# Routing step of the fused attention and mixture-of-experts kernel: the PSUM tile for its prefix sums and totals, where its stages pause, and how many shared-expert blocks run before the routed ones

A Trainium2 kernel in Tile, reviewed for correctness before it was run.

## The reference

~~~python
import numpy as np
import jax
import jax.numpy as jnp
def _softmax(x, axis=-1):
    return jax.nn.softmax(x, axis=axis)
def _gelu(x):
    return jax.nn.gelu(x, approximate=True)
def _silu(x):
    return jax.nn.silu(x)
def _sigmoid(x):
    return jax.nn.sigmoid(x)
def _layernorm(x, axis=-1, eps=1e-05):
    m = jnp.mean(x, axis=axis, keepdims=True)
    v = jnp.var(x, axis=axis, keepdims=True)
    return (x - m) / jnp.sqrt(v + eps)
def _scatter_add(tgt, idx, src, axis=0):
    return tgt.at[idx].add(src)
def _segment_sum(src, seg, n):
    return jax.ops.segment_sum(src, seg, n)
kernel_name = 'mk_prb_d1_jaxref_r8_bfec6f'
def setup_inputs(seed: int=0):
    np.random.seed(seed)
    _w = jnp.asarray
    def _L0_attn_setup():
        import jax, jax.numpy as jnp
        import numpy as np
        HEAD_NUM = 16
        NEG_BIG = 1000000.0
        key = jax.random.key(seed)
        ks = jax.random.split(key, 5)
        E = 128
        B, S = (1, 512)
        x = jax.random.normal(ks[0], (B, S, E), dtype=jnp.float32)
        W1 = jax.random.normal(ks[1], (E, 3 * E), dtype=jnp.float32) * (1.0 / np.sqrt(E))
        b1 = jax.random.normal(ks[2], (3 * E,), dtype=jnp.float32) * 0.02
        Wp = jax.random.normal(ks[3], (E, E), dtype=jnp.float32) * (1.0 / np.sqrt(E))
        bp = jax.random.normal(ks[4], (E,), dtype=jnp.float32) * 0.02
        return {'x': x, 'W1': W1, 'b1': b1, 'Wp': Wp, 'bp': bp}
    _L0_attn_in = _L0_attn_setup()
    def _L0_ffn_setup():
        import jax, jax.numpy as jnp
        import numpy as np
        TOP_K = 2
        def _ffn(x, gw, uw, dw):
            return jax.nn.silu(x @ gw.T) * (x @ uw.T) @ dw.T
        key = jax.random.key(seed)
        ks = jax.random.split(key, 8)
        w = lambda k, shape: jax.random.normal(k, shape, jnp.float32) * 0.02
        return dict(x=jax.random.normal(ks[0], (4, 256, 128), jnp.float32), gate_w=w(ks[1], (8, 128)), expert_gate=w(ks[2], (8, 352, 128)), expert_up=w(ks[3], (8, 352, 128)), expert_down=w(ks[4], (8, 128, 352)), shared_gate=w(ks[5], (352, 128)), shared_up=w(ks[6], (352, 128)), shared_down=w(ks[7], (128, 352)))
    _L0_ffn_in = _L0_ffn_setup()
    _d = {'L0_attn_x': _L0_attn_in['x'], 'L0_attn_W1': _L0_attn_in['W1'], 'L0_attn_b1': _L0_attn_in['b1'], 'L0_attn_Wp': _L0_attn_in['Wp'], 'L0_attn_bp': _L0_attn_in['bp'], 'L0_ffn_gate_w': _L0_ffn_in['gate_w'], 'L0_ffn_expert_gate': _L0_ffn_in['expert_gate'], 'L0_ffn_expert_up': _L0_ffn_in['expert_up'], 'L0_ffn_expert_down': _L0_ffn_in['expert_down'], 'L0_ffn_shared_gate': _L0_ffn_in['shared_gate'], 'L0_ffn_shared_up': _L0_ffn_in['shared_up'], 'L0_ffn_shared_down': _L0_ffn_in['shared_down']}
    _x0 = _d['L0_attn_x']
    _d['L0_attn_x'] = jax.random.normal(jax.random.fold_in(jax.random.key(seed), 1), (8, 512, 128), dtype=_x0.dtype)
    del _x0
    return _d
def reference(L0_attn_x, L0_attn_W1, L0_attn_b1, L0_attn_Wp, L0_attn_bp, L0_ffn_gate_w, L0_ffn_expert_gate, L0_ffn_expert_up, L0_ffn_expert_down, L0_ffn_shared_gate, L0_ffn_shared_up, L0_ffn_shared_down):
    def _L0_attn_ref(x, W1, b1, Wp, bp):
        import jax, jax.numpy as jnp
        import numpy as np
        HEAD_NUM = 16
        NEG_BIG = 1000000.0
        B, S, E = x.shape
        H = HEAD_NUM
        d = E // H
        dk = jnp.asarray(d, x.dtype) ** 0.5
        h = x @ W1 + b1
        h = jnp.swapaxes(h.reshape(B, S, H, 3 * d), 1, 2)
        q, k, v = (h[..., :d], h[..., d:2 * d], h[..., 2 * d:])
        w = jnp.einsum('bhqd,bhkd->bhqk', q, k) / dk
        mask = jnp.tril(jnp.ones((S, S), dtype=x.dtype))
        w = jax.nn.softmax(w * mask - (1.0 - mask) * NEG_BIG, axis=-1)
        a = jnp.einsum('bhqk,bhkd->bhqd', w, v)
        a = jnp.swapaxes(a, 1, 2).reshape(B, S, E)
        return a @ Wp + bp
    def _L0_ffn_ref(x, gate_w, expert_gate, expert_up, expert_down, shared_gate, shared_up, shared_down):
        import jax, jax.numpy as jnp
        import numpy as np
        TOP_K = 2
        def _ffn(x, gw, uw, dw):
            return jax.nn.silu(x @ gw.T) * (x @ uw.T) @ dw.T
        B, S, H = x.shape
        xf = x.reshape(-1, H)
        T = xf.shape[0]
        E = expert_gate.shape[0]
        shared = _ffn(xf, shared_gate, shared_up, shared_down)
        logits = xf @ gate_w.T
        probs = jax.nn.softmax(logits, axis=-1)
        topw, topi = jax.lax.top_k(probs, TOP_K)
        topw = topw / (topw.sum(-1, keepdims=True) + 1e-20)
        comb = jnp.zeros((T, E), xf.dtype).at[jnp.arange(T)[:, None], topi].add(topw)
        def body(acc, ws):
            gw, uw, dw, wcol = ws
            return (acc + _ffn(xf, gw, uw, dw) * wcol[:, None], None)
        routed, _ = jax.lax.scan(body, jnp.zeros_like(xf), (expert_gate, expert_up, expert_down, comb.T))
        return (shared + routed).reshape(B, S, H)
    x = L0_attn_x
    xn = _layernorm(x, axis=-1)
    x = x + _L0_attn_ref(xn, L0_attn_W1, L0_attn_b1, L0_attn_Wp, L0_attn_bp) + _L0_ffn_ref(xn, L0_ffn_gate_w, L0_ffn_expert_gate, L0_ffn_expert_up, L0_ffn_expert_down, L0_ffn_shared_gate, L0_ffn_shared_up, L0_ffn_shared_down)
    return x
_drawn_inputs = setup_inputs
def setup_inputs(seed=0):
    import zlib
    import numpy as np
    out = dict(_drawn_inputs(seed))
    spreads = {}
    factors = {'L0_attn_b1': 17.328,
     'L0_attn_bp': 15.961,
     'L0_ffn_gate_w': 8.0,
     'L0_ffn_expert_gate': 8.0,
     'L0_ffn_expert_up': 8.0,
     'L0_ffn_expert_down': 8.0,
     'L0_ffn_shared_gate': 5.959,
     'L0_ffn_shared_up': 5.908,
     'L0_ffn_shared_down': 5.937}
    for name, (base, spread) in spreads.items():
        noise = np.random.default_rng([zlib.crc32(name.encode()), seed]).standard_normal(out[name].shape)
        drawn = base * np.exp(spread * noise) if base else spread * noise
        out[name] = jnp.asarray(drawn.astype(out[name].dtype))
    for name, factor in factors.items():
        out[name] = (out[name] * factor).astype(out[name].dtype)
    return out
~~~

## The kernel before

This version passed the check below.

~~~python
import struct
from contextlib import ExitStack
from functools import partial
import concourse.bass as bass
import concourse.tile as tile
from concourse import mybir
from concourse.bass import ds, ts
from concourse.masks import make_identity
from concourse._compat import with_exitstack
F32 = mybir.dt.float32
I32 = mybir.dt.int32
BF16 = mybir.dt.bfloat16
AF = mybir.ActivationFunctionType
ALU = mybir.AluOpType
AX = mybir.AxisListType
PSUM = bass.MemoryType.PSUM
PE = mybir.EngineType.PE
SP = mybir.EngineType.SP
DVE = mybir.EngineType.DVE
ACT = mybir.EngineType.Activation
DRAM = bass.MemoryType.DRAM
SYNC = mybir.DependencyInfo(mybir.DependencyClass.Sync, mybir.DependencyReason.DATA)
P = 128
B, S, E = 8, 512, 128
H, D = 16, 8
NC = S // P
NT = B * NC
NG = H // 4
HH = H // 2
NU = 3
NV = 2
AHEAD = 8
EARLY = 9
NE = 8
FF = 352
NF = 3
FP = NF * P
TOPK = 2
NP = TOPK * NT * P
BLK = P
MB = 2
PAIR = MB * BLK
NB = (NP // BLK + NE - 1 + MB - 1) // MB * MB
LAG = 3
EPS = 1e-5
MASKED = -1e30
PAIR_OF_ONES = struct.unpack("<f", b"\x80\x3f\x80\x3f")[0]
QK = 9 * D
@with_exitstack
def attn_moe_kernel(
    ctx: ExitStack,
    tc: tile.TileContext,
    x: bass.AP,
    w1q: bass.AP,
    w1k: bass.AP,
    bq: bass.AP,
    bk: bass.AP,
    w1v: bass.AP,
    bv: bass.AP,
    wp: bass.AP,
    bp: bass.AP,
    gate_w: bass.AP,
    w_exp: bass.AP,
    out: bass.AP,
):
    nc = tc.nc
    const = ctx.enter_context(tc.tile_pool(name="const", bufs=1))
    ctx.enter_context(tc.manual_schedule(engines={PE, DVE, ACT, SP}))
    eps_sb = const.tile([P, 1], F32, name="eps_sb")
    nc.vector.memset(eps_sb, EPS)
    x_sb = const.tile([P, NT, E], F32, name="x_sb")
    w1q_sb = const.tile([E, P], F32, name="w1q_sb")
    w1k_sb = const.tile([E, P], F32, name="w1k_sb")
    bq_sb = const.tile([P, 1], F32, name="bq_sb")
    bk_sb = const.tile([P, 1], F32, name="bk_sb")
    w1v_sb = const.tile([E, H * D], F32, name="w1v_sb")
    bv_sb = const.tile([P, H, D], F32, name="bv_sb")
    gate_sb = const.tile([E, NE], F32, name="gate_sb")
    ws_sb = const.tile([P, 3 * FP], F32, name="ws_sb")
    wp_sb = const.tile([E, E], F32, name="wp_sb")
    bp_sb = const.tile([P, E], F32, name="bp_sb")
    def load_x(b):
        nc.sync.dma_start(x_sb[:, ts(b, NC), :], x[b].rearrange("(c p) e -> p c e", p=P))
    root = const.tile([P, 1], F32, name="root")
    nc.scalar.activation(root, eps_sb, AF.Sqrt)
    load_x(0)
    nc.sync.dma_start(w1q_sb, w1q)
    nc.sync.dma_start(w1k_sb, w1k)
    nc.scalar.dma_start(gate_sb, gate_w)
    nc.scalar.dma_start(bq_sb, bq)
    nc.scalar.dma_start(bk_sb, bk)
    nc.scalar.dma_start(w1v_sb, w1v)
    load_x(1)
    nc.sync.dma_start(bv_sb.rearrange("p h d -> p (h d)"), bv.to_broadcast([P, H * D]))
    for b in range(2, B):
        load_x(b)
    nc.sync.dma_start(ws_sb, w_exp[NE])
    ident = const.tile([P, P], F32, name="ident")
    make_identity(nc, ident)
    v_ext = []
    for i in range(NV):
        t = const.tile([P, NC, H, 32], F32, name=f"v_ext{i}")
        v_ext.append(t)
    qs, ks = [], []
    for i in range(NU):
        q = const.tile([P, HH, S], BF16, name=f"qs{i}")
        k = const.tile([P, HH, S], BF16, name=f"ks{i}")
        qs.append(q)
        ks.append(k)
    nc.gpsimd.memset(ks[0][64:96].rearrange("p h s -> p (h s)").bitcast(F32), PAIR_OF_ONES)
    for t in v_ext:
        nc.gpsimd.memset(t, 0.0)
        nc.gpsimd.memset(t[:, :, :, D : D + 1], 1.0)
    mask_q = const.tile([P, P], BF16, name="mask_q")
    mask_k = const.tile([P, P], BF16, name="mask_k")
    for m, sign in ((mask_q, 1), (mask_k, -1)):
        nc.gpsimd.memset(m, 0.0)
        nc.gpsimd.affine_select(
            out=m, in_=m, pattern=[[-sign, P]], compare_op=ALU.is_ge, fill=MASKED,
            base=0, channel_multiplier=sign,
        )
    ident16 = const.tile([P, P], BF16, name="ident16")
    nc.scalar.copy(ident16, ident)
    ones16 = const.tile([P, P], BF16, name="ones16")
    nc.gpsimd.memset(ones16, 1.0)
    before = const.tile([P, P], BF16, name="before")
    nc.gpsimd.affine_select(
        out=before, in_=ones16, pattern=[[1, P]], compare_op=ALU.is_gt, fill=0.0,
        base=0, channel_multiplier=-1,
    )
    count_i = const.tile([P, NB], I32, name="count_i")
    nc.gpsimd.iota(count_i, pattern=[[1, NB]], base=0, channel_multiplier=0)
    rank = const.tile([P, NE], F32, name="rank")
    for e in range(NE):
        nc.vector.memset(rank[:, e : e + 1], float(NE - e))
    upto = const.tile([P, NE, NE], F32, name="upto")
    nc.gpsimd.memset(upto, 1.0)
    nc.gpsimd.affine_select(
        out=upto, in_=upto, pattern=[[1, NE], [-1, NE]], compare_op=ALU.is_ge, fill=0.0,
        base=0, channel_multiplier=0,
    )
    xnT = const.tile([E, NT * P], F32, name="xnT")
    rows_attT = const.tile([P, NT * P], F32, name="rows_attT")
    rows = rows_attT.rearrange("p (t e) -> p t e", e=E)
    attT = rows_attT
    weight = const.tile([P, TOPK, NT], F32, name="weight")
    slot = const.tile([P, TOPK, NT], I32, name="slot")
    expert = const.tile([P, NB], I32, name="expert")
    dram1 = ctx.enter_context(tc.tile_pool(name="dram1", bufs=1, space=DRAM))
    slots = dram1.tile([NB * BLK, E], F32, name="slots")
    results = dram1.tile([NB * BLK, E], F32, name="results")
    def pool(name, bufs, **kw):
        return ctx.enter_context(tc.tile_pool(name=name, bufs=bufs, **kw))
    dram = pool("scratch", 2, space=DRAM)
    qk = pool("qk", 1)
    at = pool("at", 2)
    pr = pool("prob", 4)
    hid = pool("hid", 2)
    res = pool("res", 3)
    w_ps = pool("w_ps", 1, space=PSUM)
    m_ps = pool("m_ps", 1, space=PSUM)
    av_ps = pool("av_ps", 1, space=PSUM)
    gu_ps = pool("gu_ps", 1, space=PSUM)
    mi_ps = pool("mi_ps", 2, space=PSUM)
    def misc(shape, name, dtype=F32):
        return mi_ps.tile(shape, dtype, tag="mi", name=name)
    a_sb, in_dram, parts_of = {}, {}, {}
    def project_qk(b, i):
        if i == 0:
            p_new = qk.tile([P, 2, 3, S], BF16, name="parts")
            r_new = qk.tile([P, 2, S], F32, name="rest")
            parts_of[b] = p_new, r_new
        parts, rest = parts_of[b]
        w, bias = ((w1q_sb, bq_sb), (w1k_sb, bk_sb))[i]
        ps = misc([P, S], "qk_ps")
        nc.tensor.matmul(ps, lhsT=w, rhs=xnT[:, ts(b, S)], start=True, stop=True)
        nc.scalar.activation(parts[:, i, 0, :], ps, AF.Identity, bias=bias)
        nc.vector.scalar_tensor_tensor(
            rest[:, i, :], ps, bias, parts[:, i, 0, :], ALU.add, ALU.subtract
        )
    def split_qk(b, i):
        parts, rest = parts_of[b]
        nc.scalar.copy(parts[:, i, 1, :], rest[:, i, :])
        nc.vector.tensor_tensor(parts[:, i, 2, :], rest[:, i, :], parts[:, i, 1, :], ALU.subtract)
        if i == 0:
            dq = dram.tile([3, D * H, S], BF16, name="dq")
            nc.sync.dma_start(dq.rearrange("p m s -> m p s"), parts[:, 0])
            in_dram[b] = (dq.rearrange("p (d h) s -> (p d) h s", h=H),)
        else:
            dk = dram.tile([5, D * H, S], BF16, name="dk")
            nc.sync.dma_start(dk[:3].rearrange("p m s -> m p s"), parts[:, 1])
            nc.sync.dma_start(dk[3:].rearrange("p m s -> m p s"), parts[:, 1, :2])
            in_dram[b] += (dk.rearrange("p (d h) s -> (p d) h s", h=H),)
    def project_v(b):
        ps = misc([P, NC, H, D], "v_ps")
        for c in range(NC):
            nc.tensor.matmul(
                ps[:, c].rearrange("p h d -> p (h d)"),
                lhsT=xnT[:, ts(b * NC + c, P)], rhs=w1v_sb, start=True, stop=True,
            )
        nc.vector.tensor_tensor(
            v_ext[b % NV][:, :, :, :D], ps,
            bv_sb.unsqueeze(1).to_broadcast([P, NC, H, D]), ALU.add,
        )
    def fetch(u):
        b, half = divmod(u, 2)
        heads = ds(half * HH, HH)
        rows_q, rows_k = in_dram[b]
        for r in range(3):
            at_ = slice(24 * r, 24 * r + 24)
            nc.sync.dma_start(qs[u % NU][at_], rows_q[:, heads])
            d = nc.sync.dma_start(ks[u % NU][at_], rows_k[8 * r : 8 * r + 24, heads])
        return d.ins
    def scores(out_, n, jj, i, queries):
        u, h = n // 2 % NU, n % 2 * 4 + jj
        q, k = qs[u][:, h, :], ks[u][:, h, :]
        if queries:
            lhsT, rhs = q[:QK, ts(i, P)], k[:QK, : (i + 1) * P]
        else:
            lhsT, rhs = k[: QK + 3, ts(i, P)], q[: QK + 3, i * P :]
        nc.tensor.matmul(out_, lhsT=lhsT, rhs=rhs, start=True, stop=False)
    def masked(out_, m):
        nc.tensor.matmul(out_, lhsT=ident16, rhs=m, start=False, stop=True)
    TILES = [("wide", 0), ("wide", 2), ("mixed", 0), ("mixed", 2), ("half", 0)]
    NTILES = len(TILES)
    def fill(n, kind, j, queries):
        ps = (m_ps if queries else w_ps).tile([P, 2, S], F32, name="sc" if queries else "scT")
        m = mask_q if queries else mask_k
        by_width = {(i + 1) * P if queries else S - i * P: i for i in range(NC)}
        def diagonal(w):
            return w - P if queries else 0
        for t in range(2):
            if kind == "half":
                for u in range(2):
                    scores(ps[:, t, ts(u, 2 * P)], n, 2 * t + u, by_width[2 * P], queries)
                    at_ = u * 2 * P + diagonal(2 * P)
                    masked(ps[:, t, at_ : at_ + P], m)
                continue
            at_ = 0
            for w in (S,) if kind == "wide" else (3 * P, P):
                scores(ps[:, t, at_ : at_ + w], n, j + t, by_width[w], queries)
                d = at_ + diagonal(w)
                masked(ps[:, t, d : d + P], m)
                at_ += w
        return ps
    row_max = {}
    def maxima(n, kind, j):
        ps = fill(n, kind, j, True)
        if (kind, j) == TILES[0]:
            m_new = at.tile([P, 4, NC], F32, name="row_max")
            row_max[n] = m_new
        m = row_max[n]
        if kind == "wide":
            found = [(ps, m[:, j : j + 2, 3])]
        elif kind == "mixed":
            found = [
                (ps[:, :, : 3 * P], m[:, j : j + 2, 2]),
                (ps[:, :, 3 * P :], m[:, j : j + 2, 0]),
            ]
        else:
            found = [(ps.rearrange("p t (u k) -> p (t u) k", u=2), m[:, :, 1])]
        for x_, out_ in found:
            nc.vector.tensor_reduce(out_, x_, AX.X, ALU.max)
    def shift_parts(n):
        m = row_max.pop(n).rearrange("p j c -> p (j c)")
        parts = at.tile([P, 3, 16], BF16, name="m_parts")
        rest = at.tile([P, 16], F32, name="m_rest")
        nc.vector.scalar_tensor_tensor(parts[:, 0], m, -2.0, m, ALU.mult, ALU.add)
        nc.vector.scalar_tensor_tensor(rest, m, -1.0, parts[:, 0], ALU.mult, ALU.subtract)
        nc.vector.scalar_tensor_tensor(parts[:, 1], rest, 2.0, rest, ALU.mult, ALU.subtract)
        nc.vector.tensor_tensor(parts[:, 2], rest, parts[:, 1], ALU.subtract)
        return parts
    def shift(n, parts):
        ps = misc([48, P], "mT_ps", BF16)
        nc.tensor.transpose(ps, parts.rearrange("p r m -> p (r m)"), ident16)
        mT = at.tile([48, P], BF16, name="mT")
        nc.vector.tensor_copy(mT, ps)
        for r in range(3):
            nc.sync.dma_start(
                qs[n // 2 % NU][QK + r : QK + r + 1, ts(n % 2, 4), :].rearrange(
                    "o h (c s) -> o (h c) s", s=P
                ),
                mT[ts(r, 16)],
            )
    def weigh(n, kind, j):
        ps = fill(n, kind, j, False)
        pT = pr.tile([P, 2, S], F32, name="pT")
        nc.scalar.activation(pT, ps, AF.Exp, scale=D**-0.5)
        return pT
    def attend(n, tiles, av):
        b, g = divmod(n, NG)
        def add(jj, c, weights):
            nc.tensor.matmul(
                av[32 * jj : 32 * jj + 32, c * P :], lhsT=v_ext[b % NV][:, c, 4 * g + jj, :],
                rhs=weights, start=(c == 0), stop=(c == NC - 1), skip_group_check=True,
            )
        heads = [(j + t, pT[:, t]) for _, j, pT in reversed(tiles) for t in range(2)]
        kind = tiles[0][0]
        if kind == "wide":
            for jj, w in heads:
                add(jj, 0, w)
        elif kind == "mixed":
            for jj, w in heads:
                add(jj, 1, w[:, : 3 * P])
            for jj, w in heads:
                add(jj, 3, w[:, 3 * P :])
        else:
            for t, w in heads:
                for u in range(2):
                    add(2 * t + u, 2, w[:, ts(u, 2 * P)])
    group_sums = {}
    def evacuate(n, av):
        o_sb = at.tile([P, S], F32, name="o_sb")
        nc.scalar.copy(o_sb, av)
        group_sums[n] = o_sb
    def divide(n):
        b, g = divmod(n, NG)
        o_sb = group_sums.pop(n)
        ot = misc([P, NC, 4, 32], "ot")
        for c in range(NC):
            nc.tensor.transpose(ot[:, c].rearrange("p j s -> p (j s)"), o_sb[:, ts(c, P)], ident)
        rden = at.tile([P, NC, 4, 1], F32, name="rden")
        nc.vector.reciprocal(rden, ot[:, :, :, D : D + 1])
        if g == 0:
            a_new = at.tile([P, NC, E], F32, name="a_new")
            a_sb[b] = a_new
        nc.vector.tensor_tensor(
            a_sb[b][:, :, ts(g, 4 * D)].rearrange("p c (j d) -> p c j d", d=D),
            ot[:, :, :, :D], rden.to_broadcast([P, NC, 4, D]), ALU.mult,
        )
    def turn(b):
        ps = misc([E, S], "aT_ps")
        for c in range(NC):
            nc.tensor.transpose(ps[:, ts(c, P)], a_sb[b][:, c, :], ident)
        nc.scalar.copy(attT[:, ts(b, S)], ps)
    def offset(b):
        xb = x_sb[:, ts(b, NC), :]
        with tc.issue_after(sent[-1]):
            nc.gpsimd.tensor_tensor(xb, xb, bp_sb.unsqueeze(1).to_broadcast([P, NC, E]), ALU.add)
    def join(b):
        ps = misc([P, NC, E], "p_ps")
        for c in range(NC):
            nc.tensor.matmul(
                ps[:, c], lhsT=attT[:, ts(b * NC + c, P)], rhs=wp_sb, start=True, stop=True
            )
        xb = x_sb[:, ts(b, NC), :]
        nc.vector.tensor_tensor(xb, ps, xb, ALU.add)
    stream = [("shared", j) for j in range(EARLY)]
    stream += [("routed", j) for j in range(NB // MB)]
    stream += [("shared", j) for j in range(EARLY, NT // MB)]
    weights, held, turned, hidden = {}, {}, {}, {}
    later_pools = {}
    sent, stored = [], []
    def load_weights(k, c):
        if k >= len(stream) or stream[k][0] == "shared":
            return
        j = MB * stream[k][1] + c
        e = nc.sync.value_load(expert[0:1, j : j + 1], min_val=0, max_val=NE - 1)
        w = later_pools["wexp"].tile([P, 3 * FP], F32, name="w")
        nc.sync.dma_start(w, w_exp[ds(e, 1)].rearrange("o p f -> p (o f)"))
        weights.setdefault(k, []).append(w)
    def load_slots(k):
        if k >= len(stream) or stream[k][0] == "shared":
            return
        j = stream[k][1]
        s = later_pools["inp"].tile([P, MB, E], F32, name="s")
        d = nc.sync.dma_start(s, slots[ts(j, PAIR)].rearrange("(c p) e -> p c e", p=P))
        for i in sent:
            tc.add_manual_dep(d.ins, i.name, SYNC, reason="any pair may be in this block")
        held[k] = s
    def turn_slots(k):
        kind, j = stream[k]
        if kind == "shared":
            turned[k] = [ws_sb], xnT[:, ts(j, PAIR)]
            return
        s = held.pop(k)
        ps = misc([E, PAIR], "s_ps")
        for c in range(MB):
            nc.tensor.transpose(ps[:, ts(c, P)], s[:, c, :], ident)
        sT = later_pools["inp"].tile([E, PAIR], F32, name="sT")
        nc.scalar.copy(sT, ps)
        turned[k] = weights[k], sT
    def chunk(k, f):
        w, sT = turned[k]
        if f == 0:
            h_new = hid.tile([P, NF, PAIR], F32, name="h")
            hidden[k] = h_new
        h = hidden[k]
        gu = gu_ps.tile([P, 2, PAIR], F32, name="gu")
        for i in range(2):
            for c in range(len(w)):
                part = ts(c, PAIR // len(w))
                nc.tensor.matmul(
                    gu[:, i, part], lhsT=w[c][:, ds(i * FP + f * P, P)], rhs=sT[:, part],
                    start=True, stop=True,
                )
        th = res.tile([P, PAIR], F32, name="th")
        nc.scalar.activation(th, gu[:, 0], AF.Tanh, scale=0.5)
        nc.vector.scalar_tensor_tensor(th, th, 1.0, gu[:, 0], ALU.add, ALU.mult)
        nc.vector.tensor_tensor(h[:, f], gu[:, 1], th, ALU.mult)
    def down(k):
        kind, j = stream[k]
        w, _ = turned.pop(k)
        h = hidden.pop(k)
        y = misc([P, MB, E], "y")
        for c in range(MB):
            for f in range(NF):
                nc.tensor.matmul(
                    y[:, c], lhsT=h[:, f, ts(c, P)],
                    rhs=w[c % len(w)][:, ds(2 * FP + f * P, P)],
                    start=(f == 0), stop=(f == NF - 1),
                )
        if kind == "routed":
            o = res.tile([P, MB, E], F32, name="o")
            nc.scalar.copy(o, y)
            nc.scalar.dma_start(results[ts(j, PAIR)].rearrange("(c p) e -> p c e", p=P), o)
            stored.append(j)
            return
        xb = x_sb[:, ts(j, MB), :]
        nc.vector.scalar_tensor_tensor(xb, y, 0.5, xb, ALU.mult, ALU.add)
    def experts():
        turn_slots(0)
        for k in range(len(stream)):
            yield partial(chunk, k, 0), [partial(down, k - 1)] if k else []
            for c in range(MB):
                load_weights(k + 2, c)
            if k + 1 == EARLY:
                load_slots(k + 1)
            if k >= EARLY:
                load_slots(k + 2)
            yield partial(chunk, k, 1), [partial(turn_slots, k + 1)] if k + 1 < len(stream) else []
            if k + 1 == EARLY:
                load_slots(k + 2)
            yield partial(chunk, k, 2), []
        yield None, [partial(down, len(stream) - 1)]
    def send(i, t):
        d = nc.gpsimd.indirect_dma_start(
            slots, bass.IndirectOffsetOnAxis(ap=slot[:, i, t : t + 1], axis=0), rows[:, t, :], None,
        )
        if sent:
            tc.declare_no_dep(d.ins, group="sends", reason="no two pairs share a slot")
        tc.add_to_no_dep_group("sends", d.ins)
        sent.append(d.ins)
    got = {}
    def collect(t, i):
        r = later_pools["got"].tile([P, E], F32, name="r")
        nc.gpsimd.indirect_dma_start(
            r, None, results, bass.IndirectOffsetOnAxis(ap=slot[:, i, t : t + 1], axis=0)
        )
        got[t, i] = r
    def add_up(t, i):
        nc.vector.scalar_tensor_tensor(
            x_sb[:, t, :], got.pop((t, i)), weight[:, i, t : t + 1], x_sb[:, t, :],
            ALU.mult, ALU.add,
        )
    beside = experts()
    aside = []
    late = []
    total_steps = B * NG * NTILES
    ready = {}
    def due(step, f):
        ready.setdefault(step, []).append(f)
    def look(t):
        n, i = divmod(t, NTILES)
        maxima(n, *TILES[i])
        if i == NTILES - 1:
            parts = shift_parts(n)
            due(t - AHEAD + 1, partial(shift, n, parts))
    def side(step, most):
        for f in ready.pop(step, []):
            f()
        for _ in range(most):
            if aside:
                aside.pop(0)()
    def extra():
        do, more = next(beside, (None, []))
        if do is not None:
            do()
        aside.extend(more)
    early = ExitStack()
    ro = early.enter_context(tc.tile_pool(name="router", bufs=1))
    ln = early.enter_context(tc.tile_pool(name="ln", bufs=3))
    count = ro.tile([P, NB], F32, name="count")
    nc.gpsimd.tensor_copy(count, count_i)
    logits = ro.tile([P, NT, NE], F32, name="logits")
    zeros = ro.tile([P, 1, E], F32, name="zeros")
    nc.gpsimd.memset(zeros, 0.0)
    none = ro.tile([P, NT, NE], BF16, name="none")
    nc.vector.memset(none, 0.0)
    mv = ro.tile([P, NT, 2], F32, name="mv")
    rstd = ro.tile([P, NT], F32, name="rstd")
    less = ro.tile([P, NT], F32, name="less")
    def clear(behind):
        step = 12
        for at_ in range(0, NB, step):
            d = nc.gpsimd.dma_start(
                slots[at_ * P : (at_ + step) * P].rearrange("(c p) e -> p c e", p=P),
                zeros.to_broadcast([P, step, E]),
            )
            tc.add_manual_dep(d.ins, behind.name, SYNC, reason="the queues are theirs till then")
    def measure(t0, t1):
        for t in range(t0, t1):
            stats = ln.tile([P, 6], F32, name="stats")
            nc.vector.bn_stats(stats, x_sb[:, t, :])
            nc.vector.bn_aggr(mv[:, t, :], stats)
    def scale(b0, b1):
        these = slice(b0 * NC, b1 * NC)
        std = ln.tile([P, (b1 - b0) * NC], F32, name=f"std{b0}", bufs=1)
        nc.scalar.activation(std, mv[:, these, 1], AF.Sqrt, bias=eps_sb)
        nc.vector.reciprocal(rstd[:, these], std)
        nc.vector.scalar_tensor_tensor(
            less[:, these], mv[:, these, 0], -1.0, rstd[:, these], ALU.mult, ALU.mult
        )
    def norm(b):
        tp = misc([E, S], "tp")
        for c in range(NC):
            t = b * NC + c
            if c % 2:
                nc.scalar.activation(
                    rows[:, t, :], x_sb[:, t, :], AF.Identity,
                    bias=less[:, t : t + 1], scale=rstd[:, t : t + 1],
                )
            else:
                nc.vector.scalar_tensor_tensor(
                    rows[:, t, :], x_sb[:, t, :], rstd[:, t : t + 1],
                    less[:, t : t + 1].to_broadcast([P, E]), ALU.mult, ALU.add,
                )
            nc.tensor.transpose(tp[:, ts(c, P)], rows[:, t, :], ident)
        nc.scalar.copy(xnT[:, ts(b, S)], tp)
    def gate(b):
        lg = misc([P, NC, NE], "lg")
        for c in range(NC):
            nc.tensor.matmul(
                lg[:, c, :], lhsT=xnT[:, ts(b * NC + c, P)], rhs=gate_sb, start=True, stop=True
            )
        nc.scalar.copy(logits[:, ts(b, NC), :], lg)
    def spread(v):
        return v.unsqueeze(2).to_broadcast([P, NT, NE])
    def route():
        rank_b = rank.unsqueeze(1).to_broadcast([P, NT, NE])
        lmax = ro.tile([P, NT], F32, name="lmax")
        nc.vector.tensor_reduce(lmax, logits, AX.X, ALU.max)
        left = logits
        hots, tops = [], [lmax]
        for i in range(TOPK):
            if i:
                rest = ro.tile([P, NT, NE], F32, name="rest")
                nc.vector.scalar_tensor_tensor(rest, hots[0], MASKED, logits, ALU.mult, ALU.add)
                left = rest
                top = ro.tile([P, NT], F32, name=f"top{i}")
                nc.vector.tensor_reduce(top, left, AX.X, ALU.max)
                tops.append(top)
                yield
            cand = ro.tile([P, NT, NE], F32, name=f"cand{i}")
            nc.vector.tensor_tensor(cand, left, spread(tops[i]), ALU.is_equal)
            nc.vector.tensor_tensor(cand, cand, rank_b, ALU.mult)
            if not i:
                yield
            first = ro.tile([P, NT], F32, name=f"first{i}")
            nc.vector.tensor_reduce(first, cand, AX.X, ALU.max)
            hot = ro.tile([P, NT, NE], F32, name=f"hot{i}")
            nc.vector.tensor_tensor(hot, cand, spread(first), ALU.is_equal)
            hots.append(hot)
        both = ro.tile([P, NT, NE], BF16, name="both")
        nc.vector.tensor_tensor(both, hots[0], hots[1], ALU.add)
        yield
        mine = ro.tile([P, NE], F32, name="mine")
        nc.vector.tensor_reduce(mine, both.rearrange("p t e -> p e t"), AX.X, ALU.add)
        mine16 = ro.tile([P, NE], BF16, name="mine16")
        nc.vector.tensor_copy(mine16, mine)
        place = misc([P, NT, NE], "place")
        nc.tensor.matmul(place, lhsT=before, rhs=none, start=True, stop=False)
        for t in range(NT - 1):
            nc.tensor.matmul(
                place[:, t + 1 :], lhsT=ones16,
                rhs=both[:, t : t + 1].to_broadcast([P, NT - 1 - t, NE]),
                start=False, stop=False, skip_group_check=True,
            )
        nc.tensor.matmul(place, lhsT=before, rhs=both, start=False, stop=True)
        total_ps = misc([P, NE], "total_ps")
        nc.tensor.matmul(total_ps, lhsT=ones16, rhs=mine16, start=True, stop=True)
        total = ro.tile([P, NE], F32, name="total")
        nc.vector.tensor_copy(total, total_ps)
        most = NT * P // BLK
        full_at = ro.tile([P, most], F32, name="full_at")
        nc.vector.tensor_scalar_mul(full_at, count[:, :most], float(BLK))
        over = ro.tile([P, NE, most], F32, name="over")
        nc.vector.tensor_tensor(
            over, total.unsqueeze(2).to_broadcast([P, NE, most]),
            full_at.unsqueeze(1).to_broadcast([P, NE, most]), ALU.is_gt,
        )
        blocks = ro.tile([P, NE], F32, name="blocks")
        nc.vector.tensor_reduce(blocks, over, AX.X, ALU.add)
        sums = ro.tile([P, NE, NE], F32, name="sums")
        nc.vector.tensor_tensor(
            sums, upto, blocks.unsqueeze(1).to_broadcast([P, NE, NE]), ALU.mult
        )
        ends = ro.tile([P, NE], F32, name="ends")
        nc.vector.tensor_reduce(ends, sums, AX.X, ALU.add)
        starts = ro.tile([P, NE], F32, name="starts")
        nc.vector.tensor_tensor(starts, ends, blocks, ALU.subtract)
        where = ro.tile([P, NT, NE], F32, name="where")
        nc.vector.scalar_tensor_tensor(
            where, starts.unsqueeze(1).to_broadcast([P, NT, NE]), float(BLK), place,
            ALU.mult, ALU.add,
        )
        yield
        for i in range(TOPK):
            own = ro.tile([P, NT, NE], F32, name=f"own{i}")
            nc.vector.tensor_tensor(own, where, hots[i], ALU.mult)
            own_sum = ro.tile([P, NT], F32, name=f"own_sum{i}")
            nc.vector.tensor_reduce(own_sum, own, AX.X, ALU.add)
            nc.vector.tensor_copy(slot[:, i], own_sum)
        for i in range(TOPK):
            for t in range(NT):
                send(i, t)
        yield
        done = ro.tile([P, NB, NE], F32, name="done")
        nc.vector.tensor_tensor(
            done, count.unsqueeze(2).to_broadcast([P, NB, NE]),
            ends.unsqueeze(1).to_broadcast([P, NB, NE]), ALU.is_ge,
        )
        which = ro.tile([P, NB], F32, name="which")
        nc.vector.tensor_reduce(which, done, AX.X, ALU.add)
        nc.vector.tensor_scalar_min(expert, which, float(NE - 1))
        yield
        prob = ro.tile([P, NT, NE], F32, name="prob")
        nc.vector.tensor_tensor(prob, logits, spread(lmax), ALU.subtract)
        nc.scalar.activation(prob, prob, AF.Exp)
        psum = ro.tile([P, NT], F32, name="psum")
        nc.vector.tensor_reduce(psum, prob, AX.X, ALU.add)
        nc.vector.reciprocal(psum, psum)
        chosen = []
        for i in range(TOPK):
            p_ = ro.tile([P, NT], F32, name=f"p{i}")
            nc.vector.tensor_tensor(p_, tops[i], lmax, ALU.subtract)
            nc.scalar.activation(p_, p_, AF.Exp)
            nc.vector.tensor_tensor(p_, p_, psum, ALU.mult)
            chosen.append(p_)
        wsum = ro.tile([P, NT], F32, name="wsum")
        nc.vector.scalar_tensor_tensor(
            wsum, chosen[0], 1e-20, chosen[1], ALU.add, ALU.add
        )
        nc.vector.reciprocal(wsum, wsum)
        for i in range(TOPK):
            nc.vector.scalar_tensor_tensor(
                weight[:, i], chosen[i], 0.5, wsum, ALU.mult, ALU.mult
            )
    routing = route()
    done_routing = []
    def some_routing():
        if not done_routing and next(routing, "end") == "end":
            done_routing.append(True)
            early.close()
            later_pools["wexp"] = pool("wexp", 3 * MB)
            later_pools["inp"] = pool("inp", 3)
            later_pools["got"] = pool("got", 10)
    measure(0, NC)
    scale(0, 1)
    norm(0)
    measure(NC, 3 * NC)
    project_qk(0, 0)
    measure(3 * NC, 3 * NC + 2)
    split_qk(0, 0)
    project_qk(0, 1)
    measure(3 * NC + 2, 4 * NC)
    split_qk(0, 1)
    behind = fetch(0)
    scale(1, 4)
    for i in range(1, NU):
        nc.sync.dma_start(ks[i][QK : QK + 3], ks[0][QK : QK + 3])
    fetch(1)
    clear(behind)
    project_v(0)
    gate(0)
    norm(1)
    measure(4 * NC, NT)
    scale(4, B)
    gate(1)
    norm(2)
    gate(2)
    nc.sync.dma_start(wp_sb, wp)
    nc.sync.dma_start(bp_sb, bp.to_broadcast([P, E]))
    whole = 3
    gathers = [(t, i) for t in range(NT) for i in range(TOPK)]
    spare = total_steps + whole - NF * len(stream)
    alone = {total_steps - 2 - 2 * i for i in range(spare)}
    for t in range(AHEAD):
        look(t)
        if t < AHEAD - whole:
            norm(t + 3)
            gate(t + 3)
        else:
            extra()
            some_routing()
        side(t - AHEAD, 1)
    for n in range(B * NG):
        b, g = divmod(n, NG)
        waiting = []
        if g == 0 and b + 1 < B:
            due(5 * n + 3, partial(project_qk, b + 1, 0))
            due(5 * n + 4, partial(split_qk, b + 1, 0))
            due(5 * n + 4, partial(project_qk, b + 1, 1))
            due(5 * n + 5, partial(split_qk, b + 1, 1))
            due(5 * n + 5, partial(project_v, b + 1))
        if g == 2:
            due(5 * n + 2, partial(offset, b))
        for i, (kind, j) in enumerate(TILES):
            step = n * NTILES + i
            if i == 3 and n % 2 == 1 and (n + 3) // 2 < 2 * B:
                fetch((n + 3) // 2)
            waiting.append((kind, j, weigh(n, kind, j)))
            if step not in alone:
                extra()
            if step + AHEAD < total_steps:
                look(step + AHEAD)
            some_routing()
            for f in late:
                f()
            late = []
            if i == 1:
                av = av_ps.tile([P, S], F32, name="av")
            if i in (1, 3, 4):
                late = [partial(attend, n, waiting, av)]
                waiting = []
            side(step, 1)
            if len(stored) == NB // MB:
                for _ in range(2 + step % 2):
                    if gathers:
                        collect(*gathers[0])
                        due(step + LAG, partial(add_up, *gathers.pop(0)))
        late.append(partial(evacuate, n, av))
        due(step + 2, partial(divide, n))
        if g == NG - 1:
            due(step + 3, partial(turn, b))
            due(step + 4, partial(join, b))
    for f in late:
        f()
    while aside or beside is not None:
        do, more = next(beside, (None, []))
        if do is None and not more and not aside:
            break
        if do is not None:
            do()
        aside.extend(more)
        while aside:
            aside.pop(0)()
    for step in sorted(ready):
        for f in ready[step]:
            f()
    while gathers:
        collect(*gathers[0])
        add_up(*gathers.pop(0))
    for b in range(B):
        nc.sync.dma_start(out[b].rearrange("(c p) e -> p c e", p=P), x_sb[:, ts(b, NC), :])
_OUT = (B, S, E)
def _lay_out(inp):
    import numpy as np
    a = {k: np.asarray(v) for k, v in inp.items()}
    w1 = a["L0_attn_W1"].reshape(E, H, 3 * D)
    b1 = a["L0_attn_b1"].reshape(H, 3 * D)
    def by_dim(v):
        return np.swapaxes(v, -1, -2).reshape(*v.shape[:-2], D * H)
    def experts(name):
        return np.concatenate([a[f"L0_ffn_expert_{name}"], a[f"L0_ffn_shared_{name}"][None]], axis=0)
    pad = ((0, 0), (0, 0), (0, FP - FF))
    w_gate = np.pad(experts("gate").transpose(0, 2, 1), pad)
    w_up = np.pad(experts("up").transpose(0, 2, 1), pad)
    w_down = np.pad(experts("down"), pad)
    w_down = w_down.reshape(NE + 1, E, NF, P).transpose(0, 3, 2, 1).reshape(NE + 1, P, FP)
    arrays = {
        "x": a["L0_attn_x"],
        "w1q": by_dim(w1[:, :, :D]),
        "w1k": by_dim(w1[:, :, D : 2 * D]),
        "bq": by_dim(b1[:, :D]).reshape(P, 1),
        "bk": by_dim(b1[:, D : 2 * D]).reshape(P, 1),
        "w1v": w1[:, :, 2 * D :].reshape(E, H * D),
        "bv": b1[:, 2 * D :].reshape(1, H * D),
        "wp": a["L0_attn_Wp"],
        "bp": a["L0_attn_bp"].reshape(1, E),
        "gate_w": a["L0_ffn_gate_w"].T,
        "w_exp": np.concatenate([w_gate, w_up, w_down], axis=2),
    }
    return {f"in_{k}_dram": np.ascontiguousarray(v) for k, v in arrays.items()}
def kernel(**inputs):
    import concourse.bacc as bacc
    from concourse.bass_utils import run_bass_kernel_spmd
    nc = bacc.Bacc("TRN2", target_bir_lowering=False, num_devices=1)
    arrays = _lay_out(inputs)
    args = [
        nc.dram_tensor(k, v.shape, mybir.dt.from_np(v.dtype), kind="ExternalInput").ap()
        for k, v in arrays.items()
    ]
    args.append(nc.dram_tensor("out_0_dram", _OUT, F32, kind="ExternalOutput").ap())
    with tile.TileContext(nc) as tc:
        attn_moe_kernel(tc, *args)
    r = run_bass_kernel_spmd(nc, [arrays], core_ids=[0])
    return r.results[0]["out_0_dram"]
~~~

## The change

The router's prefix counts and its per-expert totals now share one PSUM bank, so the step takes one slot of the `mi` ring instead of two. A new `yield` after the matmuls puts attention and expert work of the vector engine ahead of its copy of `total`. Routing therefore ends one step later. `EARLY` rises from 9 to 10, so one more shared block covers the wait for the token sends before the first routed block needs its slots.

~~~diff
--- before.py
+++ after.py
@@ -29,9 +29,9 @@
 HH = H // 2
 NU = 3
 NV = 2
 AHEAD = 8
-EARLY = 9
+EARLY = 10
 NE = 8
 FF = 352
 NF = 3
 FP = NF * P
@@ -567,19 +567,20 @@
         mine = ro.tile([P, NE], F32, name="mine")
         nc.vector.tensor_reduce(mine, both.rearrange("p t e -> p e t"), AX.X, ALU.add)
         mine16 = ro.tile([P, NE], BF16, name="mine16")
         nc.vector.tensor_copy(mine16, mine)
-        place = misc([P, NT, NE], "place")
+        sums_ps = misc([P, NT + 1, NE], "place")
+        place, total_ps = sums_ps[:, :NT], sums_ps[:, NT]
         nc.tensor.matmul(place, lhsT=before, rhs=none, start=True, stop=False)
         for t in range(NT - 1):
             nc.tensor.matmul(
                 place[:, t + 1 :], lhsT=ones16,
                 rhs=both[:, t : t + 1].to_broadcast([P, NT - 1 - t, NE]),
                 start=False, stop=False, skip_group_check=True,
             )
         nc.tensor.matmul(place, lhsT=before, rhs=both, start=False, stop=True)
-        total_ps = misc([P, NE], "total_ps")
         nc.tensor.matmul(total_ps, lhsT=ones16, rhs=mine16, start=True, stop=True)
+        yield
         total = ro.tile([P, NE], F32, name="total")
         nc.vector.tensor_copy(total, total_ps)
         most = NT * P // BLK
         full_at = ro.tile([P, most], F32, name="full_at")
~~~

## The check

The check is the build for the chip, then a run in the instruction-level simulator with its race detector on. The run must end, and the outputs must be finite and agree with the reference within bounds. The ways it can end:

A. it passes
B. a data race: two accesses to the same memory (SBUF, PSUM or DRAM) that nothing orders, a PSUM bank conflict among them
C. a semaphore race: a wait that different increments can meet, or an increment or clear that is not ordered with a wait and can change what the wait sees
D. deadlock or hang: instructions wait on each other for ever, whether the build finds the cycle, the simulator stops, or the run times out
E. NaN or inf turns up in an output or on the way
F. wrong values: finite, but they differ from the reference by more than the check allows
G. a read of memory that was never written or still holds another tile's data, or an access out of bounds
H. the build refuses the kernel: no space, an operand or instruction that the hardware rules do not allow, or a check of the builder such as low-precision accumulation
I. the chip stops the program with an error

## The review, before the run

**Shared bank.** `misc([P, NT + 1, NE], "place")` holds 33 × 8 = 264 fp32, or 1056 bytes, inside one 2 KiB bank.
- `place` covers columns 0–255 and `total_ps` columns 256–263, so they are disjoint.
- `place[:, t + 1 :]` slices a view of NT entries, so it cannot run into the total's columns.
- Slicing a view again is already done with `pT[:, t]` and then `w[:, : 3 * P]`.

**Written bits.** The total's `start=True` clears the bits of the whole bank. By the Trainium skill's page "PSUM — Partial Sum Buffer", it clears the bits and leaves the data alone.
- The `place` group has already closed with `start=False, stop=True`. PE is under `manual_schedule`, so the order holds.
- No matmul adds to `place` afterwards.
- `down` uses the same pattern: group c=1 starts in the bank that holds the finished c=0.

**Slot held over the new `yield`.** This place deserves the least trust. `mi_ps` has two buffers, and `sums_ps` now lives until `where` reads `place` one call later. If two further `mi` tiles were written in between, the second could need the held slot. PE would then wait on a vector instruction queued behind work that needs PE.
- Routing calls 1–3 fall at t = 5, 6, 7. Call 4 (matmuls) falls at step 0 and call 5 (`where`) at step 1.
- After call 4, `late` is empty and `ready` has nothing for step 0. The `shift` dues fall at −3, 2, 7 and so on, and `project_qk(1, 0)` is due at step 3.
- `aside` holds exactly `down(0)`, since `turn_slots(1)` was popped at t = 6. That gives one tile, `y`, in the other slot, read by DVE at once.
- At step 1, `weigh`, `chunk(1, 1)` and `look(9)` use `w_ps`, `gu_ps` and `m_ps`. None takes an `mi` tile before call 5.
- The next `mi` tile is `mT_ps` at step 2, after `where`. No cycle forms, even with strict rotation.

**Later routing stages.**
- Sends move to step 2, `expert` to step 3, and the end of routing with the new pools to step 4.
- The first `offset` is at step 12, so `sent[-1]` exists.
- The first `load_weights` of a routed block comes from k = 8, f = 1, at step 22. The first `load_slots` is at step 25. Both find `later_pools` filled.
- `turn(0)` overwrites `rows` at step 22. Tile orders it behind the sends that read them, and the sends depend on nothing later.

**Stream with `EARLY = 10`.** It has 10 shared, 36 routed and 6 shared blocks, 52 as before, so `spare` = 7 and `alone` are unchanged.
- At k = 9 the generator loads slots 10, then 11; at k = 10 it loads 12. Each precedes its `turn_slots`.
- `wexp` (6 buffers) still covers three blocks of two weights.
- Shared blocks 10–15 still run at k = 46–51, so every token pair gets its shared output once.

**Gathers.** The last routed block is k = 45, and `down(45)` runs at step 135.
- Steps 135–159 issue 13 × 3 + 12 × 2 = 63 of 64 gathers. The final `while gathers` loop takes the last one.
- With `LAG = 3`, at most 8 `r` tiles are live against 10 buffers.
- Late `add_up` calls stay in `ready` and are flushed.
- All 36 result stores precede the first gather, and Tile tracks `results`.

**Safe by inspection.**
- PSUM still needs 2 + 2 + 1 + 1 + 2 = 8 banks.
- The early SBUF pools hold the same tiles, and the later pools are unchanged.
- Arithmetic and dtypes are unchanged. The accumulations into `x_sb` are ordered by Tile, and only their order shifts.
- The `slots` clears, the no-dep group of sends and the manual dependencies of `load_slots` are untouched.

Chances: A 93%, B 1%, C 0.5%, D 2.5%, E 0.5%, F 1%, G 0.5%, H 1%, I 0%.

Forecast: A

## The result

The version passed the check.

## An earlier try

An earlier version of this change deadlocked:

~~~text
DeadlockException: Deadlock detected!
Tile y_671 (needed by I-672, InstMatmult from kernel.py::408) is waiting for a slot of tag 'mi' of pool 'mi_ps' (bufs=2); all of that tag's slots are held by place_635, total_ps_669.
If the tiles on a line above must be live at the same time, raise bufs= for their tag or give some of them another tag.
  line 796, in kernel: with tile.TileContext(nc) as tc:
~~~

From that version to this one:

~~~diff
--- before.py
+++ after.py
@@ -568,7 +568,8 @@
         nc.vector.tensor_reduce(mine, both.rearrange("p t e -> p e t"), AX.X, ALU.add)
         mine16 = ro.tile([P, NE], BF16, name="mine16")
         nc.vector.tensor_copy(mine16, mine)
-        place = misc([P, NT, NE], "place")
+        sums_ps = misc([P, NT + 1, NE], "place")
+        place, total_ps = sums_ps[:, :NT], sums_ps[:, NT]
         nc.tensor.matmul(place, lhsT=before, rhs=none, start=True, stop=False)
         for t in range(NT - 1):
             nc.tensor.matmul(
@@ -577,7 +578,6 @@
                 start=False, stop=False, skip_group_check=True,
             )
         nc.tensor.matmul(place, lhsT=before, rhs=both, start=False, stop=True)
-        total_ps = misc([P, NE], "total_ps")
         nc.tensor.matmul(total_ps, lhsT=ones16, rhs=mine16, start=True, stop=True)
         yield
         total = ro.tile([P, NE], F32, name="total")
~~~

## Which parts matter

Each of these was run through the same check:

- the change without its part at lines 33 to 33 (from `EARLY = 9`) of the kernel before: passed the check
- the change without its part at lines 580 to 582 (from `total_ps = misc([P, NE], "total_ps")`) of the kernel before: passed the check

## Why

The riskiest place is the new `yield`, because a PSUM tile of the two-buffer tag `mi` now stays live while other code runs. Four variants decide this point.

- Two tiles and no `yield`: the kernel before passed.
- Two tiles and the `yield`: the earlier try deadlocked.
- One merged tile and the `yield`: this version passed.
- The change without its part at lines 580 to 582: passed. That variant gives `total_ps` its own tile again and takes the `yield` out.

A merged tile without the `yield` and with a single slot was not run.

**Code order in the earlier try.** The routing calls fall at t = 5, 6 and 7 and then one per step, so the fourth runs in step 0. It writes `place`, then `total_ps`, and pauses. Later in step 0, `side(step, 1)` pops `down(0)`, which the generator had handed over together with `chunk(1, 0)`; its matmuls first write `y`. Only the fifth call, in step 1, holds `nc.vector.tensor_copy(total, total_ps)` and the `where` instruction that reads `place`.

The tool names `y_671` as the waiter and `place_635` and `total_ps_669` as the holders. The holders come first, and their last readers come after `y`. The rest of the cycle is read from the code. With DVE under `manual_schedule`, `down`'s `scalar_tensor_tensor(xb, y, 0.5, xb, ...)` stands before the copy of `total`. That read needs `y`, `y` needs a slot, and a slot needs a DVE instruction behind the read.

**Why one tile is enough.** `sums_ps` holds one slot across the `yield`, and `y` takes the other. DVE reads `y`, then reaches `total` and `where`, which free the bank. Step 1 writes no `mi` tile before the fifth call: `weigh`, `chunk(1, 1)` and `look(9)` use `w_ps`, `gu_ps` and `m_ps`. The next `mi` tile is `mT_ps`, from the `shift` due at step 2.

**Sharing the bank.** 33 × 8 fp32 values are 1056 bytes, which fits a 2 KiB bank, and the columns are disjoint. The total's `start=True` clears the written-bits of the whole bank but not its data, by the Trainium skill's page "PSUM — Partial Sum Buffer". It is safe because `nc.tensor.matmul(place, lhsT=before, rhs=both, start=False, stop=True)` stands before it. On a chip, were the total's matmul moved above that line, the last `place` matmul would overwrite the partial sum instead of adding to it. That slip was not run.

**The later end of routing.** Routing now ends in step 4, and only then are `later_pools` filled. Their first use is `load_weights` for k + 2 = 10, at step 22. With `EARLY = 9` it comes at step 19, and that run passed, so the check does not need `EARLY = 10`. The stream has 52 entries either way, so `spare` stays 7. The last routed `down` runs at step 135 and opens the gathers; at most 8 `r` tiles are live against 10 buffers.

**Not settled.** No run shows whether the `yield` or `EARLY = 10` saves time. None shows how many more `mi` tiles could stand between the `yield` and `where` before a cycle forms.

## On a chip

The pass leaves speed open: nothing shown times the new pause or the tenth early block. The bank-sharing rule rests on the PSUM page, which reports it as measured on trn2 silicon, but this kernel's own run on a chip is not shown.

## The review in hindsight

The review was right, and the deciding step was its trace of the slot held over the `yield`. It counted the routing calls to steps 0 and 1, found "`aside` holds exactly `down(0)`", and concluded "That gives one tile, `y`, in the other slot". That `y` is the tile the earlier try's message names as the waiter, so the review found the exact spot where a second held slot would be fatal.

It also closed the bank-wide clear by noting that "The `place` group has already closed".

One sentence is hedged, and rightly. "If two further `mi` tiles were written in between, the second could need the held slot" holds if the first of the two is still live, or if slots rotate strictly. The tool's message speaks only of all slots being held, and a second tile might reuse the slot of `y` once it is read. No run tests this, and the forecast did not depend on it, because only one tile lies in between.

## What to carry to other kernels

When a pause is added inside a stage that holds PSUM tiles, list every tile of the same tag that other code first writes before the held tiles' last reads, and compare the number live at once with `bufs`. Two tiles that were safe without the pause can deadlock with it, as the earlier try did. Putting two results into one bank frees a slot, but where both write the same partition quadrants, the first accumulation group must be finished before the second one's `start=True` clears the bank's written-bits.
